# A change to a kernel

A Trainium2 kernel in raw Bass. Each change is traced through the code before it is run; then its result is given, and at the end why.

## The inputs

From the reference program:

~~~python
kernel_name = 'mk_adaln_d2_jaxref_r8_19e8a1'
~~~

The reference program's inputs, by name, type and shape:

~~~text
L0_attn_x: float32 [1, 2048, 128]
L0_attn_ln_w: float32 [4, 128]
L0_attn_ln_b: float32 [4, 128]
L0_attn_log_dt: float32 [4, 128]
L0_attn_A_re_log: float32 [4, 128, 32]
L0_attn_A_im: float32 [4, 128, 32]
L0_attn_C_re: float32 [4, 128, 32]
L0_attn_C_im: float32 [4, 128, 32]
L0_attn_D_skip: float32 [4, 128]
L0_attn_W_out: float32 [4, 256, 128]
L0_attn_b_out: float32 [4, 256]
L0_ffn_P_w: float32 [64, 128]
L0_ffn_U1: float32 [12, 64]
L0_ffn_U2: float32 [12, 64]
L0_ffn_U3: float32 [12, 64]
L0_ffn_W1: float32 [12, 512, 128]
L0_ffn_W2: float32 [12, 128, 512]
L0_ffn_b2: float32 [12, 128]
L0_c: float32 [1, 128]
L0_wmod: float32 [128, 768]
L1_attn_Wq: float32 [128, 128]
L1_attn_Wf: float32 [128, 128]
L1_attn_Wi: float32 [128, 128]
L1_attn_Wo: float32 [128, 128]
L1_ffn_wqkv: float32 [2, 128, 1536]
L1_ffn_q_scale: float32 [2, 64]
L1_ffn_k_scale: float32 [2, 64]
L1_ffn_wo: float32 [2, 512, 128]
L1_ffn_ln_g: float32 [2, 128]
L1_ffn_ln_b: float32 [2, 128]
L1_ffn_w1: float32 [2, 128, 682]
L1_ffn_b1: float32 [2, 682]
L1_ffn_w2: float32 [2, 341, 128]
L1_ffn_b2: float32 [2, 128]
L1_c: float32 [1, 128]
L1_wmod: float32 [128, 768]
~~~

## The kernel

This version passes the check below. Parts that the changes do not touch are left out, as marked.

~~~python
import math
from contextlib import ExitStack
import numpy as np
import concourse.bass as bass
from concourse import mybir
STAGE = "full"
F32 = mybir.dt.float32
F32R = mybir.dt.float32r
ALU = mybir.AluOpType
ACT = mybir.ActivationFunctionType
AX = mybir.AxisListType
P = 128
N_TOK = 2048
TILES = N_TOK // P
BLOCKS = N_TOK // 512
EPS_LN = 1e-5
S4_LAYERS = 4
MODES = 32
GROUPS = P // MODES
HG = P // GROUPS
CHUNK = 64
# ... lines 22 to 31 left out
PIECES = 4
PIECE = HG // PIECES
# ... lines 34 to 36 left out
AHEAD = 3
LIN_HEADS, LIN_DIM = 16, 8
DEPTH, HEADS, HEAD_DIM, WINDOW = 2, 8, 64, 64
FF = int(P * 4 * 2 / 3)
FF_CHUNKS = [(0, P), (P, P), (2 * P, FF - 2 * P)]
KEYS = WINDOW + P
QK_SCALE = 8.0
MASKED = -1e30
def rotary_tables():
    half = np.arange(0, HEAD_DIM, 2, dtype=np.float32)
    inv = (1.0 / 10000.0 ** (half / HEAD_DIM)).astype(np.float32)
    t = np.arange(N_TOK, dtype=np.float32)
    freqs = (t[:, None] * inv[None, :]).astype(np.float32).astype(np.float64)
    base = (half.astype(np.float64) + 0.4 * HEAD_DIM) / (1.4 * HEAD_DIM)
    power = (t.astype(np.float64) - N_TOK // 2) / float(WINDOW // 2)
    scale = base[None, :] ** power[:, None]
    cos, sin = np.cos(freqs), np.sin(freqs)
    two = lambda a, b: np.concatenate([a, b], axis=1).astype(np.float32)
# ... lines 55 to 63 left out
class Chain:
    def __init__(self, engine, semaphore):
        self.engine, self.semaphore = engine, semaphore
        self.n = self.base = self.seen = 0
    def mark(self, instruction):
        instruction.then_inc(self.semaphore, 1)
        self.seen += 1
        self.n = self.base + self.seen
    def wait(self):
        self.engine.wait_ge(self.semaphore, self.n)
# ... lines 74 to 78 left out
        self.base, self.seen = step * per_step + self.start, 0
        self.n = self.base
    def leave(self, steps):
        assert self.seen == self.per_step, (self.seen, self.per_step)
        self.n = self.base = self.start + steps * self.per_step
        self.seen = 0
def program(nc, dram, out, stage):
    ctx = ExitStack()
    with ctx:
        sems = {}
        def sem(name):
            if name not in sems:
                sems[name] = ctx.enter_context(nc.semaphore(name))
            return sems[name]
# ... lines 93 to 106 left out
        bank = [ctx.enter_context(nc.psum_tensor(f"bank{i}", [P, 512], F32)) for i in range(8)]
# ... lines 108 to 119 left out
        top = [0]
        def keep(*dims, parts=P):
            n = int(np.prod(dims))
            for start, end, tensor in stretches:
                if top[0] < end < top[0] + n:
                    top[0] = end
            at = top[0]
            top[0] += n
            return carve(at, *dims, parts=parts)
# ... lines 129 to 131 left out
        hT = keep(N_TOK)
# ... lines 133 to 136 left out
        mod = keep(12)
        one_plus = keep(12)
# ... lines 139 to 152 left out
        top[0] = phase_base = KEPT
# ... lines 154 to 163 left out
        z_tok = keep(TILES, P)
# ... lines 165 to 193 left out
        top[0] = phase_base
# ... lines 195 to 211 left out
        top[0] = at_shares
        moe_norm = keep(TILES, P)
# ... lines 214 to 220 left out
        top8 = keep(TILES * ROUTERS, 8)
# ... lines 222 to 241 stand in the diff
        wo_sb = keep(4, P)
        wf1_sb = keep(2 * FF)
        wf2_sb = keep(3, P)
        cols = keep(9)
        qk_rows = keep(4, HEAD_DIM)
        mask_sb = keep(KEYS)
        norms = keep(TILES, 2, HEADS)
        inv_norm = keep(TILES, 2, HEADS)
        row_max = keep(2, HEADS)
        row_scale = keep(2, HEADS)
# ... lines 252 to 258 stand in the diff
        v_tok = keep(TILES, 512)
        v_low = keep(TILES, 256, parts=HEAD_DIM)
        at_work = top[0]
        scaled = keep(4, TILES, HEAD_DIM)
        q_rot = keep(2, 512)
        k_rot = keep(2, 512)
        rot_tmp = keep(4, 512)
        squares = keep(4, 512)
        top[0] = at_work
        scores = keep(2 * HEADS, KEYS)
        probs_own = keep(2 * HEADS, P)
        probs_before = keep(2 * HEADS * WINDOW)
        probsT = keep(3 * 4, P)
        oT = keep(4, 512)
# ... lines 273 to 278 stand in the diff
        LN_A, LN_B, LN_C, LN_D = 0, 1 + S4_LAYERS, 2 + S4_LAYERS, 3 + S4_LAYERS
# ... lines 280 to 289 stand in the diff
                last.then_inc(sem("ln_tokens"), 1)
        def ln_pe_back(pe, n, normed):
            for b in range(BLOCKS):
                pe.wait_ge(sem("ln_normed" if b < 2 else "ln_normed_act"), going_back(n) * 2 + b % 2 + 1)
                for t in range(4):
                    c = 4 * b + t
                    last = nc.tensor.transpose(bank[4 + b][:, t * P:(t + 1) * P], normed[:, c, :], ident)
                last.then_inc(sem("ln_back"), 1)
        def ln_dve_stats(dve, n):
            for half in range(2):
# ... lines 300 to 304 left out
                dve.wait_ge(sem("ln_stats"), n * TILES + 8 * (half + 1))
# ... lines 306 to 312 stand in the diff
                for t in range(4):
                    c = 4 * b + t
                    last = nc.vector.tensor_scalar(normed[:, c, :], bank[b][:, t * P:(t + 1) * P],
# ... lines 316 to 321 stand in the diff
                tiles = slice(8 * half, 8 * half + 8)
                pool.wait_ge(sem("ln_aggr"), n * TILES + 8 * (half + 1))
                G_.tensor_tensor(var_eps[:, tiles], mean_var[:, tiles, 1], eps_col[:, tiles], ALU.add).then_inc(sem("ln_eps"), 1)
                if half and shared:
                    G_.tensor_tensor(neg_mean, mean_var[:, tiles, 0], neg_one, ALU.mult)
                pool.wait_ge(sem("ln_eps"), n * 2 + half + 1)
                G_.tensor_tensor(rstd[:, tiles], var_eps[:, tiles], neg_half[:, tiles], ALU.pow).then_inc(sem("ln_rstd"), 1)
# ... lines 329 to 335 stand in the diff
                    c = 4 * b + t
# ... lines 337 to 348 stand in the diff
            dve.wait_ge(sem("s4_exps"), G + 1)
# ... lines 350 to 352 left out
            V.tensor_tensor(mag, dta[:, 0, :].unsqueeze(2).to_broadcast([P, HG, NEAR]),
                            expo[:, 0:NEAR].unsqueeze(1).to_broadcast([P, HG, NEAR]), ALU.mult).then_inc(sem("s4_marg"), 1)
# ... lines 355 to 409 left out
        def s4_dve_layer(dve, chain, L, more):
# ... lines 411 to 463 left out
            for b in range(BLOCKS):
                dve.wait_ge(sem("s4_sig"), L * BLOCKS + b + 1)
                sl = slice(512 * b, 512 * b + 512)
                link(V.scalar_tensor_tensor(glu_sig[:, sl], bank[4 + 2 * (b % 2)][:, :], b_out[:, 0:1],
                                            glu_sig[:, sl], ALU.add, ALU.mult))
# ... lines 469 to 475 stand in the diff
                T.matmul(bank[4 + k][0:GROUPS, :], sel[:, 0, :], k_re[:, PIECE * k:PIECE * (k + 1), :], start=True, stop=False)
# ... lines 477 to 483 left out
            pe.sem_inc(sem("turn"), 1)
            for q in range(HG // 2):
# ... lines 486 to 489 left out
                pe.sem_inc(sem("turn"), 1)
# ... lines 491 to 517 left out
                    pe.wait_ge(sem("s4_h"), L * BLOCKS + b - 1)
# ... lines 519 to 522 left out
        def s4_act_magnitudes(act, G):
            A = nc.scalar
# ... lines 525 to 532 left out
        def s4_act_sines(act, G, which, done):
            A = nc.scalar
# ... lines 535 to 541 left out
        def s4_act_layer(act, L, more):
            A = nc.scalar
            if more:
                s4_act_magnitudes(act, L + 1)
            for k in range(PIECES):
                act.wait_ge(sem("s4_k_ps"), L * (PIECES + 1) + k + 1)
                src = bank[4 + k][0:GROUPS, :].rearrange("p (a b) -> p a b", a=PIECE)
# ... lines 549 to 608 left out
        def s4_sp_layer(sp, L, first, more):
            whole = (lambda x: x) if isinstance(L, int) else sp.snap
            one, rows, k_out = whole(L + 1), whole((L + 1) * (PIECES + 1)), whole(L * 16 + 16)
# ... lines 612 to 619 left out
                sp.wait_ge(sem("s4_h"), h)
# ... lines 621 to 626 left out
            for ri, src in ((0, pow_re), (1, pow_im)):
                for g in range(GROUPS):
                    at = CHUNK + MODES * ri
                    sp.dma_start(tp[at:at + MODES, HG * g:HG * (g + 1), :], src[32 * g:32 * g + 32]).then_inc(sem("s4_pow_moved"), 16)
            sp.wait_ge(sem("s4_k_rows"), rows)
# ... lines 632 to 635 left out
            for g in range(GROUPS):
                src = bass.AP(tensor=k_pad.tensor, offset=g * HG * 2 * CHUNK, ap=[[1, CHUNK], [2 * CHUNK, HG], [1, CHUNK]])
                sp.dma_start(tp[0:CHUNK, HG * g:HG * (g + 1), :], src).then_inc(sem("s4_toep_in"), 16)
            sp.wait_ge(sem("s4_u"), one)
            turn()
            for ri, src in ((0, u_re), (1, u_im)):
                for g in range(GROUPS):
                    at = CHUNK + MODES * ri
# ... lines 644 to 650 stand in the diff
            act.wait_ge(sem("moe_shifted"), 1)
            A.activation(weight, logit, ACT.Exp).then_inc(sem("moe_exp"), 1)
            act.wait_ge(sem("moe_w2_in"), 16)
            for e in range(EXPERTS):
                A.activation(w2_high_s[:, e], w2_low[:, e], ACT.Copy).then_inc(sem("moe_w2_high"), 1)
            def high(b, e):
                act.wait_ge(sem("moe_raw"), b * EXPERTS + e + 1)
                A.activation(x_high_s[:, e % AHEAD, :], x_low[:, e % AHEAD, :], ACT.Copy).then_inc(sem("moe_x_high"), 1)
            def block_of_tokens(b, more):
                for e in range(AHEAD, EXPERTS):
                    high(b, e)
                for m in range(HID_CHUNKS):
                    act.wait_ge(sem("moe_h"), b * HID_CHUNKS + m + 1)
                    A.activation(hid_low[:, m, :], bank[m][:, :], ACT.Gelu)
                    A.activation(hid_high_s[:, m, :], bank[m][:, :], ACT.Gelu).then_inc(sem("moe_hid_high"), 1)
                if more:
                    for e in range(AHEAD):
                        high(b + 1, e)
            for e in range(AHEAD):
                high(0, e)
            with act.Fori(0, BLOCKS - 1) as b:
                block_of_tokens(b, more=True)
# ... lines 673 to 679 stand in the diff
            groups = TILES * ROUTERS
# ... lines 681 to 697 left out
            V.tensor_tensor(g3(logit), g3(logit), top8[:, :, 0:1].to_broadcast(wide), ALU.subtract).then_inc(sem("moe_shifted"), 1)
# ... lines 699 to 702 left out
            link(V.tensor_tensor(above, above, equal, ALU.add))
            dve.wait_ge(sem("moe_exp"), 1)
            link(V.tensor_tensor(weight, weight, above, ALU.mult))
            link(V.tensor_reduce(total, g3(weight), AX.X, ALU.add))
            link(V.reciprocal(total, total))
            V.tensor_tensor(g3(weight), g3(weight), total.unsqueeze(2).to_broadcast(wide), ALU.mult).then_inc(sem("moe_weight"), 1)
# ... lines 709 to 723 stand in the diff
                V.tensor_tensor(x_low[:, e % AHEAD, :], hT[:, cols], share1[:, e, :], ALU.mult).then_inc(sem("moe_raw"), 1)
            def low(b, e):
                dve.wait_ge(sem("moe_x_high"), b * EXPERTS + e + 1)
                V.tensor_tensor(x_low_s[:, e % AHEAD, :], x_low[:, e % AHEAD, :], x_high_s[:, e % AHEAD, :],
                                ALU.subtract).then_inc(sem("moe_x_low"), 1)
            def block_of_tokens(b, more):
                for e in range(AHEAD, EXPERTS):
# ... lines 731 to 734 left out
                dve.sem_inc(sem("moe_share_free1"), 1)
# ... lines 736 to 739 left out
                dve.wait_ge(sem("moe_share_in2"), b * 16 + 16)
# ... lines 741 to 758 left out
                cols = slice(512 * b, 512 * b + 512) if isinstance(b, int) else bass.ts(b, 512)
# ... lines 760 to 769 left out
            chain.leave(BLOCKS - 1)
            block_of_tokens(BLOCKS - 1, more=False)
        def moe_pe(pe):
            T = nc.tensor
            pe.wait_ge(sem("x_s4"), BLOCKS)
            ln_pe_tokens(pe, xT)
# ... lines 776 to 782 stand in the diff
                pe.wait_ge(sem("moe_addr"), c // 4 + 1)
# ... lines 784 to 798 left out
            with pe.Fori(0, BLOCKS) as b:
                for e in range(EXPERTS):
                    pe.wait_ge(sem("moe_x_low"), b * EXPERTS + e + 1)
                    for m in range(HID_CHUNKS):
                        cols = slice(m * P, (m + 1) * P)
# ... lines 804 to 825 left out
                for e in range(2, EXPERTS):
                    pe.wait_ge(sem("moe_y_read"), b * EXPERTS + e + 1)
                    for m in range(HID_CHUNKS):
                        last = output(e, m)
# ... lines 830 to 836 stand in the diff
                    c, j = 2 * k + i // 2, i % 2
                    last = A.activation(soft[:, c, j, :], bank[k][:, i * P:(i + 1) * P], ACT.Exp,
                                        bias=neg_max[:, c, j:j + 1], accum_out=soft_sum[:, c, j:j + 1])
                last.then_inc(sem("gla_exp"), 1)
            for b in range(BLOCKS):
                act.wait_ge(sem("gla_T_ps"), 2 * b + 2)
                sl = slice(512 * b, 512 * b + 512)
                A.activation(keepT[:, sl], bank[2 * b % 8 + 1][:, :], ACT.Copy)
# ... lines 845 to 851 stand in the diff
                                bank[k][:, :].rearrange("p (i d) -> p i d", i=4), AX.X, ALU.max,
                                negate=True).then_inc(sem("gla_max"), 1)
            for k in range(8):
                dve.wait_ge(sem("gla_exp"), k + 1)
                two = slice(2 * k, 2 * k + 2)
                link(V.reciprocal(soft_sum[:, two, :], soft_sum[:, two, :]))
                link(V.tensor_scalar(soft_sum[:, two, 0:1], soft_sum[:, two, 0:1], LIN_DIM ** -0.5, None, ALU.mult))
# ... lines 859 to 861 left out
            for b in range(BLOCKS):
                dve.wait_ge(sem("gla_T_ps"), 2 * b + 1)
                V.tensor_copy(qT[:, 512 * b:512 * b + 512], bank[2 * b % 8][:, :]).then_inc(sem("gla_q"), 1)
            dve.wait_ge(sem("gla_k"), BLOCKS)
            for v in range(LIN_DIM):
                i = v % 2
                for b in range(BLOCKS):
                    dve.wait_ge(sem("gla_v_ps"), BLOCKS * v + b + 1)
                    sl = slice(512 * b, 512 * b + 512)
                    V.tensor_tensor(kv[i][:, sl], bank[b][:, :], kT[:, sl], ALU.mult).then_inc(sem("gla_kv"), 1)
# ... lines 872 to 874 left out
                V.tensor_tensor_scan(state[i], keepT, kv[i], 0.0, ALU.mult, ALU.add).then_inc(sem("gla_state"), 1)
            for b in range(BLOCKS):
                dve.wait_ge(sem("gla_o_ps"), b + 1)
                sl = slice(512 * b, 512 * b + 512)
                V.scalar_tensor_tensor(xT[:, sl], bank[4 + b][:, :], gate[:, 8:9], xT[:, sl], ALU.mult, ALU.add).then_inc(sem("gla_x"), 1)
        def gla_pe(pe):
            T = nc.tensor
            pe.wait_ge(sem("moe_x"), BLOCKS + 1)
# ... lines 883 to 889 stand in the diff
                    last.then_inc(sem("gla_logit_ps"), 1)
# ... lines 891 to 897 left out
            def values(v):
                for b in range(BLOCKS):
                    if v:
                        pe.wait_ge(sem("gla_kv"), BLOCKS * (v - 1) + b + 1)
                    T.matmul(bank[b][:, :], wi_sb[:, v, :], hT[:, 512 * b:512 * b + 512], start=True, stop=True).then_inc(sem("gla_v_ps"), 1)
# ... lines 903 to 905 left out
            for v in range(LIN_DIM):
# ... lines 907 to 909 left out
                for b in range(BLOCKS):
                    last = T.matmul(bank[4 + b][:, :], wo8_sb[:, v, :], read[v % 2][:, 512 * b:512 * b + 512],
                                    start=(v == 0), stop=(v == LIN_DIM - 1))
                    if v == LIN_DIM - 1:
                        last.then_inc(sem("gla_o_ps"), 1)
                if v < LIN_DIM - 1:
                    last.then_inc(sem("gla_read_used"), 1)
        PROJECTED = ((0, 1, 2), (3, 6, 7))
# ... lines 918 to 924 stand in the diff
                        q, k, v = PROJECTED[c % 2]
# ... lines 926 to 928 left out
                        A.activation(squares[:, 2 * (c % 2)], bank[q][:, :], ACT.Square).then_inc(sem("ff_sq"), 1)
                        A.activation(squares[:, 2 * (c % 2) + 1], bank[k][:, :], ACT.Square).then_inc(sem("ff_sq"), 1)
                    if c:
                        act.wait_ge(sem("ff_norm2"), L * TILES + c)
                        A.activation(norms[:, c - 1], norms[:, c - 1], ACT.Sqrt).then_inc(sem("ff_norm"), 1)
                    if c < TILES:
# ... lines 935 to 937 left out
                        A.activation(v_tok[:, c, :], bank[v][:, :], ACT.Copy).then_inc(sem("ff_v"), 1)
# ... lines 939 to 943 left out
                def exponentials(c):
                    act.wait_ge(sem("at_bias"), L * TILES + c + 1)
                    first = WINDOW if c == 0 else 0
                    for h in range(HEADS):
                        i = HEADS * (c % 2) + h
                        A.activation(scores[:, i, first:KEYS], scores[:, i, first:KEYS], ACT.Exp,
                                     scale=row_scale[:, c % 2, h:h + 1], bias=row_bias[:, c % 2, h:h + 1],
                                     accum_out=row_sum[:, c % 2, h:h + 1]).then_inc(sem("at_exp"), 1)
                exponentials(0)
                for c in range(TILES):
                    if c + 1 < TILES:
                        exponentials(c + 1)
                    act.wait_ge(sem("at_PT_ps"), L * 3 * TILES + 3 * c + 3)
                    A.activation(probsT[:, 4:8, :], bank[4][:, :].rearrange("p (a b) -> p a b", a=4), ACT.Copy).then_inc(sem("at_PT_act"), 1)
                    act.wait_ge(sem("at_o_ps"), L * TILES + c + 1)
                    if c % 4 == 0 and c:
# ... lines 960 to 970 stand in the diff
                        k = n * b + i
                        act.wait_ge(sem("ff_ag_ps"), L * n * BLOCKS + k + 1)
                        if b:
# ... lines 974 to 988 stand in the diff
                V.tensor_copy(sT[HEAD_DIM:P, 1:N_TOK], hT[HEAD_DIM:P, 0:N_TOK - 1]).then_inc(sem(name), 1)
            with dve.Fori(0, DEPTH) as L:
                chain.body(L, FF_DVE_LINKS)
                shift("ff_s")
                dve.wait_ge(sem("ff_tables"), L + 1)
                for c in range(TILES + 1):
                    i = c % 2
                    for j, dst in ((0, q_rot), (1, k_rot)):
                        if c < TILES:
# ... lines 998 to 1000 left out
                            src = bank[PROJECTED[i][j]]
                            row = scaled[:, 2 * j, c, :].unsqueeze(1).to_broadcast([P, HEADS, HEAD_DIM])
                            V.tensor_tensor(dst[:, i].rearrange("p (h d) -> p h d", h=HEADS),
                                            src[:, :].rearrange("p (h d) -> p h d", h=HEADS), row, ALU.mult)
                            row = scaled[:, 2 * j + 1, c, :].rearrange("p (s d) -> p s d", s=2).unsqueeze(1).to_broadcast([P, HEADS, 2, HEAD_DIM // 2])
                            V.tensor_tensor(rot_tmp[:, 2 * i + j].rearrange("p (h s d) -> p h s d", h=HEADS, s=2),
                                            src[:, :].rearrange("p (h s d) -> p h s d", h=HEADS, s=2)[:, :, ::-1, :],
                                            row, ALU.mult).then_inc(sem("ff_rot"), 1)
                        if j == 1 and c:
                            dve.wait_ge(sem("ff_norm"), L * TILES + c)
                            V.reciprocal(inv_norm[:, c - 1], norms[:, c - 1]).then_inc(sem("ff_inv"), 1)
# ... lines 1012 to 1016 left out
                dve.wait_ge(sem("ff_inv"), L * TILES + TILES)
                dve.sem_inc(sem("ff_wqkv_free"), 1)
                def masked(c, ks):
                    i = c % 2
                    first = WINDOW if c == 0 else 0
                    if c >= 2:
                        dve.wait_ge(sem("at_P"), L * TILES + c - 1)
# ... lines 1024 to 1030 left out
                def maxima(c):
                    i = c % 2
                    first = WINDOW if c == 0 else 0
# ... lines 1034 to 1040 left out
                        dve.wait_ge(sem("at_P"), L * TILES + c - 1)
                    V.reciprocal(row_inv[:, c % 2], row_sum[:, c % 2]).then_inc(sem("at_inv"), 1)
# ... lines 1043 to 1051 left out
                for c in range(TILES):
# ... lines 1053 to 1055 left out
                        dve.wait_ge(sem("at_PT_ps"), L * 3 * TILES + 3 * c + k + 1)
# ... lines 1057 to 1066 left out
                    V.tensor_copy(oT[HEAD_DIM:P, :, (c % 4) * P:(c % 4 + 1) * P],
                                  bank[7][HEAD_DIM:P, :].rearrange("p (j t) -> p j t", j=4)).then_inc(sem("at_o_odd"), 1)
                    if c % 4 == 0 and c:
                        attended(c // 4 - 1)
                attended(BLOCKS - 1)
                dve.wait_ge(sem("at_h"), L * BLOCKS + BLOCKS)
# ... lines 1073 to 1079 stand in the diff
                    sl = slice(512 * b, 512 * b + 512)
                    V.scalar_tensor_tensor(hT[:, sl], bank[4 + b % 2][:, :], cols[:, 6:7], hT[:, sl], ALU.add, ALU.add).then_inc(sem("ff_x"), 1)
                for b in range(BLOCKS):
                    for i, (at, size) in enumerate(FF_CHUNKS):
                        k = n * b + i
                        dve.wait_ge(sem("ff_gelu"), L * n * BLOCKS + k + 1)
                        V.scalar_tensor_tensor(ff_h[0:size, n * (b % 2) + i, :], bank[FF_BANKS[i][0]][0:size, :], cols[0:size, i:i + 1],
                                               ff_g[0:size, i, :], ALU.add, ALU.mult).then_inc(sem("ff_act"), 1)
# ... lines 1088 to 1091 left out
                dve.sem_inc(sem("ff_w_free"), 1)
            chain.leave(DEPTH)
            for b in range(BLOCKS):
                sl = slice(512 * b, 512 * b + 512)
                V.scalar_tensor_tensor(xT[:, sl], hT[:, sl], gate[:, 11:12], xT[:, sl], ALU.mult, ALU.add).then_inc(sem("x_ff"), 1)
        def ff_pe(pe):
            T = nc.tensor
# ... lines 1099 to 1105 stand in the diff
                def project(c):
                    q, k, v = PROJECTED[c % 2]
                    if c >= 2:
                        pe.wait_ge(sem("ff_rot"), L * 2 * TILES + 2 * (c - 1))
# ... lines 1110 to 1128 left out
                def score(c, ks):
                    first = WINDOW if c == 0 else 0
# ... lines 1131 to 1147 left out
                    last.then_inc(sem("at_PT_ps"), 1)
# ... lines 1149 to 1153 left out
                for c in range(TILES):
# ... lines 1155 to 1159 left out
                    pe.wait_ge(sem("at_P"), L * TILES + c + 1)
# ... lines 1161 to 1174 left out
                    for m in range(HEADS // 2):
# ... lines 1176 to 1181 left out
                        if c:
                            T.matmul(even, v_low[:, c - 1, HEAD_DIM * m:HEAD_DIM * (m + 1)], probsT[0:WINDOW, 8 + m, :], start=False, stop=True)
                            last = T.matmul(odd, v_tok[HEAD_DIM:P, c - 1, P * m + HEAD_DIM:P * (m + 1)], probsT[WINDOW:P, 8 + m, :], start=False, stop=True)
# ... lines 1185 to 1188 left out
                pe.wait_ge(sem("ff_s2"), L + 1)
# ... lines 1190 to 1196 stand in the diff
                        pe.wait_ge(sem("ff_x"), L * BLOCKS + b - 1)
                    for i, (at, size) in enumerate(FF_CHUNKS):
                        last = T.matmul(bank[4 + b % 2][:, :], wf2_sb[0:size, i, :], ff_h[0:size, n * (b % 2) + i, :],
# ... lines 1200 to 1205 stand in the diff
                        if b:
                            pe.wait_ge(sem("ff_act"), L * n * BLOCKS + n * (b - 1) + i + 1)
                        T.matmul(bank[g_bank][0:size, :], wf1_sb[:, FF + at:FF + at + size], rhs, start=True, stop=True)
                        T.matmul(bank[a_bank][0:size, :], wf1_sb[:, at:at + size], rhs,
                                 start=True, stop=True).then_inc(sem("ff_ag_ps"), 1)
                        if b and i == 1:
# ... lines 1212 to 1215 left out
        def _(sp):
# ... lines 1217 to 1221 left out
            sp.dma_start(expo, dram["expo"].to_broadcast([P, N_EXP])).then_inc(sem("s4_consts_in"), 16)
# ... lines 1223 to 1229 left out
            if stage != "s4d":
                sp.wait_ge(sem("x_s4"), BLOCKS)
                for dst, name in ((pw_sb, "pw"), (u_sb, "u"), (b2_sb, "b2")):
                    sp.dma_start(dst, dram[name]).then_inc(sem("moe_consts_in"), 16)
# ... lines 1234 to 1238 left out
                with sp.Fori(0, BLOCKS) as b:
                    free = sp.snap(b + 1)
                    for r, (dst, name) in enumerate(((share1, "1"), (share2, "2"))):
# ... lines 1242 to 1254 stand in the diff
                    sp.wait_ge(sem("ff_wqkv_free"), one)
                    sp.sem_inc(sem("turn"), 1)
                    sp.dma_start(wqkv_sb, dram["wqkv"][L]).then_inc(sem("ff_wqkv_in"), 16)
                    sp.dma_start(qk_rows, dram["qk_rows"][L]).then_inc(sem("ff_wqkv_in"), 16)
                    sp.wait_ge(sem("ff_tables_free"), one)
                    sp.sem_inc(sem("turn"), 1)
                    sp.dma_start(scaled, dram["tables"]).then_inc(sem("ff_wqkv_in"), 16)
                    sp.wait_ge(sem("ff_w_free"), one)
                    sp.sem_inc(sem("turn"), 1)
                    for dst, name in ((wo_sb, "wo"), (wf1_sb, "wf1"), (wf2_sb, "wf2"), (cols, "cols")):
                        sp.dma_start(dst, dram[name][L]).then_inc(sem("ff_w_in"), 16)
            sp.wait_ge(sem("result"), BLOCKS)
            sp.dma_start(out.rearrange("o (c i) d -> i (o c) d", i=P), ff_norm).then_inc(sem("stored"), 16)
            sp.wait_ge(sem("stored"), 16)
        @block.gpsimd
        def _(pool):
# ... lines 1271 to 1288 left out
            ln_pool(pool, LN_S4 + S4_LAYERS - 1, shared=False)
            if stage != "s4d":
                ln_pool(pool, LN_B, shared=True)
                for w_high_s, w_low, w_low_s, n in ((w1_high_s, w1_low, w1_low_s, "1"), (w2_high_s, w2_low, w2_low_s, "2")):
                    for e in range(EXPERTS):
                        pool.wait_ge(sem(f"moe_w{n}_high"), e + 1)
# ... lines 1295 to 1300 stand in the diff
                    if v >= 2:
                        pool.wait_ge(sem("gla_read_used"), v - 1)
# ... lines 1303 to 1341 stand in the diff
            nc.scalar.activation(cond_sig, cond, ACT.Sigmoid).then_inc(sem("cond_sig"), 1)
            act.wait_ge(sem("mod_ready"), 1)
            s4_act_magnitudes(act, 0)
# ... lines 1345 to 1351 stand in the diff
            if stage != "s4d":
                moe_act(act)
            if stage not in ("s4d", "moe"):
                gla_act(act)
            if stage == "full":
                ff_act(act)
            for b in range(BLOCKS):
                act.wait_ge(sem("result_ps"), b + 1)
                nc.scalar.activation(ff_norm[:, 4 * b:4 * b + 4, :], bank[b][:, :].rearrange("p (a b) -> p a b", a=4), ACT.Copy).then_inc(sem("result"), 1)
        @block.vector
        def _(dve):
# ... lines 1363 to 1370 left out
            link(V.tensor_copy(mod, bank[7][:, 0:12]))
            V.tensor_scalar(mod_sign, mod, 0.0, 2.0, ALU.is_ge, ALU.mult)
            V.tensor_scalar(one_plus, mod, 1.0, None, ALU.add)
            link(V.scalar_tensor_tensor(mod_abs, mod, -1.0, mod, ALU.mult, ALU.max))
            link(V.tensor_scalar(mod_abs, mod_abs, 0.25, None, ALU.max))
# ... lines 1376 to 1382 stand in the diff
            with dve.Fori(0, S4_LAYERS - 1) as L:
                chain.body(L, S4_DVE_LINKS)
                s4_dve_layer(dve, chain, L, more=True)
            chain.leave(S4_LAYERS - 1)
            s4_dve_layer(dve, chain, S4_LAYERS - 1, more=False)
            dve.wait_ge(sem("s4_h"), S4_LAYERS * BLOCKS)
            for b in range(BLOCKS):
                sl = slice(512 * b, 512 * b + 512)
                V.scalar_tensor_tensor(xT[:, sl], hT[:, sl], gate[:, 2:3], xT[:, sl], ALU.mult, ALU.add).then_inc(sem("x_s4"), 1)
# ... lines 1392 to 1399 left out
        def _(pe):
# ... lines 1401 to 1410 left out
            pe.wait_ge(sem("mod_ready"), 1)
# ... lines 1412 to 1430 left out
def kernel(**inputs):
# ... lines 1432 to 1457 left out
    qk_rows = np.stack([qs, swap(qs), ks, swap(ks)], axis=1)
    b1 = arr("L1_ffn_b1")
    cols = np.zeros((DEPTH, P, 9), np.float32)
# ... lines 1461 to 1497 left out
~~~

## The check

Each version is built for the chip and then run in the instruction-level simulator with its race detector on. The run must end, and the outputs must be finite and agree with the reference within bounds. A version can fail by a data race, a semaphore race, a deadlock, NaN or inf, wrong values, a read of memory that it has not written, or a refusal by the build. The simulator fills memory that was never written with NaN and refuses most reads of bytes that still belong to an earlier tile.

## Change 1, to the kernel above

~~~diff
--- before.py
+++ after.py
@@ -222,20 +222,6 @@
         room = keep(TILES * ROUTERS)
         total = keep(TILES * ROUTERS)
         top[0] = phase_base
-        gla_norm = keep(TILES, P)
-        wqf_sb = keep(2 * P)
-        wi_sb = keep(LIN_DIM, P)
-        wo8_sb = keep(LIN_DIM, P)
-        soft = keep(TILES, 2, P)
-        neg_max = keep(TILES, 2)
-        soft_sum = keep(TILES, 2)
-        qT = keep(N_TOK)
-        keepT = keep(N_TOK)
-        kT = keep(N_TOK)
-        kv = [keep(N_TOK) for _ in range(2)]
-        state = [keep(N_TOK) for _ in range(2)]
-        read = [keep(N_TOK) for _ in range(2)]
-        top[0] = phase_base
         sT = keep(N_TOK)
         nT = sT
         wqkv_sb = keep(3 * HEADS * HEAD_DIM)
@@ -252,7 +238,7 @@
         row_bias = keep(2, HEADS)
         row_sum = keep(2, HEADS)
         row_inv = keep(2, HEADS)
-        at_heads = top[0]
+        after_weights = at_heads = top[0]
         qhT = keep(4, N_TOK)
         khT = keep(4, N_TOK)
         ff_norm = carve(at_heads, TILES, P)
@@ -273,6 +259,21 @@
         top[0] = at_work + 4 * TILES * HEAD_DIM
         ff_g = keep(3, 512)
         ff_h = keep(6, 512)
+        top[0] = after_weights
+        gla_norm = keep(TILES, P)
+        wqf_sb = keep(2 * P)
+        wi_sb = keep(LIN_DIM, P)
+        wo8_sb = keep(LIN_DIM, P)
+        soft = keep(TILES, 2, P)
+        neg_max = keep(TILES, 2)
+        soft_sum = keep(TILES, 2)
+        qT = keep(N_TOK)
+        keepT = keep(N_TOK)
+        kT = keep(N_TOK)
+        kv = [keep(N_TOK) for _ in range(2)]
+        state = [keep(N_TOK) for _ in range(2)]
+        read = [keep(N_TOK) for _ in range(2)]
+        assert top[0] <= at_work
         share_d = nc.dram_tensor("share_d", [ROUTERS * EXPERTS, N_TOK], F32, kind="Internal").ap()
         k_pad = nc.dram_tensor("k_pad", [P, 2 * CHUNK], F32, kind="Internal").ap()
         block = ctx.enter_context(nc.Block())
@@ -280,10 +281,10 @@
         LN_S4, LN_FF = 1, 4 + S4_LAYERS
         def going_back(n):
             return n if isinstance(n, int) and n == LN_A else n - S4_LAYERS
-        def ln_pe_tokens(pe, src, written=None, base=0):
+        def ln_pe_tokens(pe, src, written=None):
             for b in range(BLOCKS):
                 if written is not None:
-                    pe.wait_ge(sem(written), base + b + 1)
+                    written(b)
                 for t in range(4):
                     c = 4 * b + t
                     last = nc.tensor.transpose(bank[b][:, t * P:(t + 1) * P], src[:, c * P:(c + 1) * P], ident)
@@ -306,7 +307,7 @@
                 nc.vector.memset(turn_mark[:, half:half + 1], 0.0)
                 for c in range(8 * half, 8 * half + 8):
                     nc.vector.bn_aggr(mean_var[:, c, :], stats[:, c, :]).then_inc(sem("ln_aggr"), 1)
-        def ln_dve(dve, n, normed):
+        def ln_dve(dve, n, normed, dst, scale, bias):
             ln_dve_stats(dve, n)
             dve.wait_ge(sem("ln_rstd"), n * 2 + 1)
             for b in range(2):
@@ -316,6 +317,10 @@
                                                    mean_var[:, c, 0:1], rstd[:, c:c + 1],
                                                    ALU.subtract, ALU.mult)
                 last.then_inc(sem("ln_normed"), 1)
+            for b in range(2):
+                dve.wait_ge(sem("ln_back"), going_back(n) * BLOCKS + b + 1)
+                nc.vector.tensor_scalar(dst[:, 512 * b:512 * b + 512], bank[4 + b][:, :], scale, bias,
+                                        ALU.mult, ALU.add).then_inc(sem("ln_out_dve"), 1)
         def ln_pool(pool, n, shared):
             G_ = nc.gpsimd
             for half in range(2):
@@ -329,7 +334,7 @@
             if shared:
                 pool.wait_ge(sem("ln_rstd"), n * 2 + 2)
                 G_.tensor_tensor(shift, neg_mean, rstd[:, tiles], ALU.mult).then_inc(sem("ln_shift"), 1)
-        def ln_act_normalise(act, n, normed):
+        def ln_act(act, n, normed, dst, scale, bias):
             act.wait_ge(sem("ln_shift"), going_back(n) + 1)
             for b in (2, 3):
                 for t in range(4):
@@ -337,12 +342,13 @@
                     last = nc.scalar.activation(normed[:, c, :], bank[b][:, t * P:(t + 1) * P], ACT.Identity,
                                                 bias=shift[:, c - 8:c - 7], scale=rstd[:, c:c + 1])
                 last.then_inc(sem("ln_normed_act"), 1)
-        def ln_act(act, n, normed, out_name, dst, scale, bias):
-            ln_act_normalise(act, n, normed)
-            for b in range(BLOCKS):
+            for b in (2, 3):
                 act.wait_ge(sem("ln_back"), going_back(n) * BLOCKS + b + 1)
                 nc.scalar.activation(dst[:, 512 * b:512 * b + 512], bank[4 + b][:, :], ACT.Identity,
-                                     bias=bias, scale=scale).then_inc(sem(out_name), 1)
+                                     bias=bias, scale=scale).then_inc(sem("ln_out_act"), 1)
+        def ln_out(engine, n, blocks):
+            for b in blocks:
+                engine.wait_ge(sem("ln_out_dve" if b < 2 else "ln_out_act"), going_back(n) * 2 + b % 2 + 1)
         CLOSE, FAR = slice(0, NEAR), slice(NEAR, N_EXP)
         def s4_dve_angles(dve, G):
             V = nc.vector
@@ -469,7 +475,8 @@
                 V.tensor_tensor(hT[:, sl], hT[:, sl], glu_sig[:, sl], ALU.add).then_inc(sem("s4_h"), 1)
         def s4_pe_layer(pe, L, first):
             T = nc.tensor
-            ln_pe_tokens(pe, hT, "ln_out" if first else "s4_h", 0 if first else (L - 1) * BLOCKS)
+            ln_pe_tokens(pe, hT, (lambda b: ln_out(pe, LN_A, (b,))) if first else
+                         (lambda b: pe.wait_ge(sem("s4_h"), (L - 1) * BLOCKS + b + 1)))
             pe.wait_ge(sem("s4_k_re"), L + 1)
             pe.wait_ge(sem("s4_k_im"), L + 1)
             for k in range(PIECES):
@@ -644,7 +651,7 @@
                     sp.dma_start(zu[at:at + MODES, HG * g:HG * (g + 1), :], src[32 * g:32 * g + 32]).then_inc(sem("s4_u_moved"), 16)
         def moe_act(act):
             A = nc.scalar
-            ln_act(act, LN_B, moe_norm, "ln_out", hT, one_plus[:, 4:5], mod[:, 3:4])
+            ln_act(act, LN_B, moe_norm, hT, one_plus[:, 4:5], mod[:, 3:4])
             act.wait_ge(sem("moe_w1_in"), 16)
             for e in range(EXPERTS):
                 A.activation(w1_high_s[:, e, :], w1_low[:, e, :], ACT.Copy).then_inc(sem("moe_w1_high"), 1)
@@ -673,7 +680,7 @@
             block_of_tokens(BLOCKS - 1, more=False)
         def moe_dve(dve, link):
             V = nc.vector
-            ln_dve(dve, LN_B, moe_norm)
+            ln_dve(dve, LN_B, moe_norm, hT, one_plus[:, 4:5], mod[:, 3:4])
             link(V.memset(fresh, 1.0))
             g3 = lambda t: t.rearrange("p c (r e) -> p (c r) e", r=ROUTERS)
             flat = lambda t: t.rearrange("p c e -> p (c e)")
@@ -709,15 +716,15 @@
             for b in range(BLOCKS):
                 dve.wait_ge(sem("moe_wT_ps"), b + 1)
                 V.tensor_copy(weightT[:, 512 * b:512 * b + 512], bank[b][0:36, :]).then_inc(sem("moe_wT"), 1)
-            dve.wait_ge(sem("ln_out"), 2 * BLOCKS)
+            ln_out(dve, LN_B, range(BLOCKS))
         def moe_dve_blocks(dve, chain):
             V = nc.vector
             for name, n in (("moe_share_free1", 1), ("moe_share_free2", 1), ("moe_y_read", 2), ("moe_x", 1)):
                 dve.sem_inc(sem(name), n)
             def raw(b, e):
                 n = b * EXPERTS + e
-                if e == 0:
-                    dve.wait_ge(sem("moe_share_in1"), b * 16 + 16)
+                if e in (0, AHEAD):
+                    dve.wait_ge(sem("moe_share_in1" if e else "moe_share_in0"), b * 16 + 16)
                 if not isinstance(n, int) or n >= AHEAD:
                     dve.wait_ge(sem("moe_x_used"), n - AHEAD + 1)
                 cols = slice(512 * b, 512 * b + 512) if isinstance(b, int) else bass.ts(b, 512)
@@ -776,7 +783,7 @@
             ln_pe_back(pe, LN_B, moe_norm)
             pe.wait_ge(sem("moe_consts_in"), 48)
             for b in range(BLOCKS):
-                pe.wait_ge(sem("ln_out"), BLOCKS + b + 1)
+                ln_out(pe, LN_B, (b,))
                 T.matmul(bank[b][0:ADDR, :], pw_sb, hT[:, 512 * b:512 * b + 512], start=True, stop=True).then_inc(sem("moe_addr_ps"), 1)
             half = TILES // 2
             for c in range(TILES):
@@ -830,7 +837,7 @@
                     last.then_inc(sem("moe_y_ps"), 1)
         def gla_act(act):
             A = nc.scalar
-            ln_act(act, LN_C, gla_norm, "ln_out", hT, one_plus[:, 7:8], mod[:, 6:7])
+            ln_act(act, LN_C, gla_norm, hT, one_plus[:, 7:8], mod[:, 6:7])
             for k in range(8):
                 act.wait_ge(sem("gla_max"), k + 1)
                 for i in range(4):
@@ -845,7 +852,9 @@
                 A.activation(kT[:, sl], bank[2 * b % 8 + 1][:, :], ACT.Copy, scale=-1.0, bias=1.0).then_inc(sem("gla_k"), 1)
         def gla_dve(dve, link):
             V = nc.vector
-            ln_dve(dve, LN_C, gla_norm)
+            for name in ("ff_wqkv_free", "ff_w_free", "ff_tables_free"):
+                dve.sem_inc(sem(name), 1)
+            ln_dve(dve, LN_C, gla_norm, hT, one_plus[:, 7:8], mod[:, 6:7])
             for k in range(8):
                 dve.wait_ge(sem("gla_logit_ps"), k + 1)
                 V.tensor_reduce(neg_max[:, 2 * k:2 * k + 2, :].rearrange("p c j -> p (c j)"),
@@ -883,7 +892,7 @@
             ln_pe_tokens(pe, xT)
             ln_pe_back(pe, LN_C, gla_norm)
             pe.wait_ge(sem("gla_w_in"), 48)
-            pe.wait_ge(sem("ln_out"), 3 * BLOCKS)
+            ln_out(pe, LN_C, range(BLOCKS))
             for c in range(TILES):
                 last = T.matmul(bank[c // 2][:, 256 * (c % 2):256 * (c % 2) + 256], hT[:, c * P:(c + 1) * P], wqf_sb, start=True, stop=True)
                 if c % 2:
@@ -918,7 +927,7 @@
         FF_BANKS = ((0, 1), (2, 3), (6, 7))
         def ff_act(act):
             A = nc.scalar
-            ln_act(act, LN_D, ff_norm, "ln_out", hT, one_plus[:, 10:11], mod[:, 9:10])
+            ln_act(act, LN_D, ff_norm, hT, one_plus[:, 10:11], mod[:, 9:10])
             with act.Fori(0, DEPTH) as L:
                 for c in range(TILES + 1):
                     if c < TILES:
@@ -960,11 +969,7 @@
                         act.wait_ge(sem("at_wo_ps"), L * BLOCKS + c // 4)
                     A.activation(oT[0:HEAD_DIM, :, (c % 4) * P:(c % 4 + 1) * P], bank[6][0:HEAD_DIM, :].rearrange("p (j t) -> p j t", j=4),
                                  ACT.Copy).then_inc(sem("at_o_even"), 1)
-                ln_act_normalise(act, LN_FF + L, ff_norm)
-                for b in range(BLOCKS):
-                    act.wait_ge(sem("ln_back"), (LN_FF - S4_LAYERS) * BLOCKS + L * BLOCKS + b + 1)
-                    A.activation(nT[:, 512 * b:512 * b + 512], bank[4 + b][:, :], ACT.Identity, bias=cols[:, 8:9],
-                                 scale=cols[:, 7:8]).then_inc(sem("ff_nT"), 1)
+                ln_act(act, LN_FF + L, ff_norm, nT, cols[:, 7:8], cols[:, 8:9])
                 n = len(FF_CHUNKS)
                 for b in range(BLOCKS):
                     for i, (at, size) in enumerate(FF_CHUNKS):
@@ -974,15 +979,44 @@
                             act.wait_ge(sem("ff_act"), L * n * BLOCKS + k - n + 1)
                         A.activation(ff_g[0:size, i, :], bank[FF_BANKS[i][1]][0:size, :], ACT.Gelu,
                                      bias=cols[0:size, 3 + i:4 + i]).then_inc(sem("ff_gelu"), 1)
+        def ff_pool_tables(pool, L):
+            pool.wait_ge(sem("ff_wqkv_in"), L * 48 + 48)
+            for i in range(4):
+                row = qk_rows[:, i, :].unsqueeze(1).to_broadcast([P, TILES, HEAD_DIM])
+                last = nc.gpsimd.tensor_tensor(scaled[:, i], scaled[:, i], row, ALU.mult)
+            last.then_inc(sem("ff_tables"), 1)
+        def ff_pool_layer(pool, chain, L):
+            for c in range(TILES + 1):
+                if c:
+                    pool.wait_ge(sem("ff_inv"), L * TILES + c)
+                    chain.wait()
+                    k8 = k_rot[:, (c - 1) % 2].rearrange("p (h d) -> p h d", h=HEADS)
+                    nc.gpsimd.tensor_tensor(k8, k8, inv_norm[:, c - 1, 1, :].unsqueeze(2).to_broadcast([P, HEADS, HEAD_DIM]),
+                                            ALU.mult).then_inc(sem("ff_k"), 1)
+                if c < TILES:
+                    i = c % 2
+                    pool.wait_ge(sem("ff_rot"), L * 2 * TILES + 2 * c + 1)
+                    nc.gpsimd.tensor_tensor(q_rot[:, i], q_rot[:, i], rot_tmp[:, 2 * i], ALU.add).then_inc(sem("ff_q"), 1)
+                    pool.wait_ge(sem("ff_rot"), L * 2 * TILES + 2 * c + 2)
+                    chain.mark(nc.gpsimd.tensor_tensor(k_rot[:, i], k_rot[:, i], rot_tmp[:, 2 * i + 1], ALU.add))
+            for c in range(TILES):
+                pool.wait_ge(sem("at_inv"), L * TILES + c + 1)
+                if c >= 2:
+                    pool.wait_ge(sem("at_PT_ps"), L * 3 * TILES + 3 * (c - 1))
+                two = slice(HEADS * (c % 2), HEADS * (c % 2 + 1))
+                inv = lambda n: row_inv[:, c % 2].unsqueeze(2).to_broadcast([P, HEADS, n])
+                if c:
+                    nc.gpsimd.tensor_tensor(probs_before.rearrange("p (h j) -> p h j", j=WINDOW)[:, two],
+                                            scores[:, two, 0:WINDOW], inv(WINDOW), ALU.mult)
+                nc.gpsimd.tensor_tensor(probs_own[:, two], scores[:, two, WINDOW:KEYS], inv(P),
+                                        ALU.mult).then_inc(sem("at_P"), 1)
+            ln_pool(pool, LN_FF + L, shared=True)
         def ff_dve(dve, chain):
             V = nc.vector
             link = chain.link
-            ln_dve(dve, LN_D, ff_norm)
+            ln_dve(dve, LN_D, ff_norm, hT, one_plus[:, 10:11], mod[:, 9:10])
             dve.wait_ge(sem("ff_consts_in"), 16)
-            dve.wait_ge(sem("ln_out"), 4 * BLOCKS)
-            dve.sem_inc(sem("ff_wqkv_free"), 1)
-            dve.sem_inc(sem("ff_w_free"), 1)
-            dve.sem_inc(sem("ff_tables_free"), 1)
+            ln_out(dve, LN_D, range(BLOCKS))
             def shift(name):
                 V.memset(sT[HEAD_DIM:P, 0:1], 0.0)
                 V.tensor_copy(sT[0:HEAD_DIM, :], hT[0:HEAD_DIM, :])
@@ -1073,7 +1107,7 @@
                 dve.wait_ge(sem("at_o_even"), L * TILES + TILES)
                 dve.sem_inc(sem("ff_tables_free"), 1)
                 shift("ff_s2")
-                ln_dve(dve, LN_FF + L, ff_norm)
+                ln_dve(dve, LN_FF + L, ff_norm, nT, cols[:, 7:8], cols[:, 8:9])
                 n = len(FF_CHUNKS)
                 def fed(b):
                     dve.wait_ge(sem("ff_y_ps"), L * BLOCKS + b + 1)
@@ -1099,7 +1133,7 @@
             pe.wait_ge(sem("gla_x"), BLOCKS)
             ln_pe_tokens(pe, xT)
             ln_pe_back(pe, LN_D, ff_norm)
-            pe.wait_ge(sem("ln_out"), 4 * BLOCKS)
+            ln_out(pe, LN_D, range(BLOCKS))
             with pe.Fori(0, DEPTH) as L:
                 pe.wait_ge(sem("ff_s"), L + 1)
                 pe.wait_ge(sem("ff_wqkv_in"), L * 48 + 48)
@@ -1190,7 +1224,6 @@
                 ln_pe_tokens(pe, sT)
                 ln_pe_back(pe, LN_FF + L, ff_norm)
                 n = len(FF_CHUNKS)
-                pe.wait_ge(sem("ff_nT"), L * BLOCKS + BLOCKS)
                 def feed(b):
                     pe.wait_ge(sem("ff_act"), L * n * BLOCKS + n * (b + 1))
                     if b >= 2:
@@ -1200,6 +1233,7 @@
                                         start=(i == 0), stop=(i == n - 1))
                     last.then_inc(sem("ff_y_ps"), 1)
                 for b in range(BLOCKS):
+                    ln_out(pe, LN_FF + L, (b,))
                     rhs = nT[:, 512 * b:512 * b + 512]
                     for i, (at, size) in enumerate(FF_CHUNKS):
                         a_bank, g_bank = FF_BANKS[i]
@@ -1242,13 +1276,16 @@
                         sp.wait_ge(sem("moe_share_free" + name), free)
                         sp.sem_inc(sem("turn"), 1)
                         rows = share_d[(r + 1) * EXPERTS:(r + 2) * EXPERTS, bass.ts(b, 512)]
-                        sp.dma_start(dst, rows.partition_broadcast(P)).then_inc(sem("moe_share_in" + name), 16)
+                        if r == 0:
+                            sp.dma_start(dst[:, 0:AHEAD], rows[0:AHEAD].partition_broadcast(P)).then_inc(sem("moe_share_in0"), 16)
+                            sp.dma_start(dst[:, AHEAD:], rows[AHEAD:].partition_broadcast(P)).then_inc(sem("moe_share_in1"), 16)
+                        else:
+                            sp.dma_start(dst, rows.partition_broadcast(P)).then_inc(sem("moe_share_in2"), 16)
             if stage not in ("s4d", "moe"):
                 sp.wait_ge(sem("moe_x"), BLOCKS + 1)
                 for dst, name in ((wqf_sb, "wqf"), (wi_sb, "wi"), (wo8_sb, "wo8")):
                     sp.dma_start(dst, dram[name]).then_inc(sem("gla_w_in"), 16)
             if stage == "full":
-                sp.wait_ge(sem("gla_x"), BLOCKS)
                 sp.dma_start(mask_sb, dram["mask"]).then_inc(sem("ff_consts_in"), 16)
                 with sp.Fori(0, DEPTH) as L:
                     one = sp.snap(L + 1)
@@ -1295,6 +1332,8 @@
                         nc.gpsimd.tensor_tensor(w_low_s[:, e], w_low[:, e], w_high_s[:, e], ALU.subtract).then_inc(sem(f"moe_w{n}_low"), 1)
             if stage not in ("s4d", "moe"):
                 ln_pool(pool, LN_C, shared=True)
+                if stage == "full":
+                    ff_pool_tables(pool, 0)
                 for v in range(LIN_DIM):
                     i = v % 2
                     pool.wait_ge(sem("gla_state"), v + 1)
@@ -1303,39 +1342,12 @@
                     nc.gpsimd.tensor_tensor(read[i], state[i], qT, ALU.mult).then_inc(sem("gla_read"), 1)
             if stage == "full":
                 ln_pool(pool, LN_D, shared=True)
-                with pool.Fori(0, DEPTH) as L:
+                with pool.Fori(0, DEPTH - 1) as L:
                     chain.body(L, TILES)
-                    pool.wait_ge(sem("ff_wqkv_in"), L * 48 + 48)
-                    for i in range(4):
-                        row = qk_rows[:, i, :].unsqueeze(1).to_broadcast([P, TILES, HEAD_DIM])
-                        last = nc.gpsimd.tensor_tensor(scaled[:, i], scaled[:, i], row, ALU.mult)
-                    last.then_inc(sem("ff_tables"), 1)
-                    for c in range(TILES + 1):
-                        if c:
-                            pool.wait_ge(sem("ff_inv"), L * TILES + c)
-                            chain.wait()
-                            k8 = k_rot[:, (c - 1) % 2].rearrange("p (h d) -> p h d", h=HEADS)
-                            nc.gpsimd.tensor_tensor(k8, k8, inv_norm[:, c - 1, 1, :].unsqueeze(2).to_broadcast([P, HEADS, HEAD_DIM]),
-                                                    ALU.mult).then_inc(sem("ff_k"), 1)
-                        if c < TILES:
-                            i = c % 2
-                            pool.wait_ge(sem("ff_rot"), L * 2 * TILES + 2 * c + 1)
-                            nc.gpsimd.tensor_tensor(q_rot[:, i], q_rot[:, i], rot_tmp[:, 2 * i], ALU.add).then_inc(sem("ff_q"), 1)
-                            pool.wait_ge(sem("ff_rot"), L * 2 * TILES + 2 * c + 2)
-                            chain.mark(nc.gpsimd.tensor_tensor(k_rot[:, i], k_rot[:, i], rot_tmp[:, 2 * i + 1], ALU.add))
-                    for c in range(TILES):
-                        pool.wait_ge(sem("at_inv"), L * TILES + c + 1)
-                        if c >= 2:
-                            pool.wait_ge(sem("at_PT_ps"), L * 3 * TILES + 3 * (c - 1))
-                        two = slice(HEADS * (c % 2), HEADS * (c % 2 + 1))
-                        inv = lambda n: row_inv[:, c % 2].unsqueeze(2).to_broadcast([P, HEADS, n])
-                        if c:
-                            nc.gpsimd.tensor_tensor(probs_before.rearrange("p (h j) -> p h j", j=WINDOW)[:, two],
-                                                    scores[:, two, 0:WINDOW], inv(WINDOW), ALU.mult)
-                        nc.gpsimd.tensor_tensor(probs_own[:, two], scores[:, two, WINDOW:KEYS], inv(P),
-                                                ALU.mult).then_inc(sem("at_P"), 1)
-                    ln_pool(pool, LN_FF + L, shared=True)
-                chain.leave(DEPTH)
+                    ff_pool_layer(pool, chain, L)
+                    ff_pool_tables(pool, L + 1)
+                chain.leave(DEPTH - 1)
+                ff_pool_layer(pool, chain, DEPTH - 1)
         @block.scalar
         def _(act):
             act.wait_ge(sem("consts_in"), 48)
@@ -1345,7 +1357,7 @@
             s4_act_decay(act, 0)
             s4_act_sines(act, 0, CLOSE, "s4_sin")
             s4_act_sines(act, 0, FAR, "s4_sin_far")
-            ln_act(act, LN_A, z_tok, "ln_out", hT, one_plus[:, 1:2], mod[:, 0:1])
+            ln_act(act, LN_A, z_tok, hT, one_plus[:, 1:2], mod[:, 0:1])
             with act.Fori(0, S4_LAYERS - 1) as L:
                 s4_act_layer(act, L, more=True)
             s4_act_layer(act, S4_LAYERS - 1, more=False)
@@ -1376,7 +1388,8 @@
             V.scalar_tensor_tensor(gate, mod_sign, -1.0, mod_abs, ALU.add, ALU.mult).then_inc(sem("mod_ready"), 1)
             dve.wait_ge(sem("s4_zero_out"), 16)
             dve.wait_ge(sem("s4_consts_in"), 32)
-            ln_dve(dve, LN_A, z_tok)
+            dve.wait_ge(sem("mod_ready"), 1)
+            ln_dve(dve, LN_A, z_tok, hT, one_plus[:, 1:2], mod[:, 0:1])
             s4_dve_angles(dve, 0)
             s4_dve_reduce(dve, chain, 0)
             s4_dve_powers(dve, chain, 0)
~~~

### Trace

1. The diff in order.
   - Layout: the GLA buffers move from `phase_base` to `after_weights`, with `assert top[0] <= at_work`.
   - `ln_pe_tokens`: takes a callable for its wait.
   - `ln_dve`: also writes `dst` blocks 0 and 1 from banks 4 and 5, and increments `ln_out_dve`.
   - `ln_act`: writes only blocks 2 and 3, from banks 6 and 7, and increments `ln_out_act`.
   - `ln_out`: waits for chosen blocks.
   - S4, MoE and GLA callers: new waits and arguments.
   - MoE share: the load is split into `moe_share_in0` and `moe_share_in1`.
   - `gla_dve`: releases the FF weight semaphores early.
   - FF: the `ff_nT` wait goes, and a per-block `ln_out(pe, LN_FF + L, (b,))` comes in.
   - SP: the `gla_x` wait goes.
   - Pool: the tables for L=0 are computed before the GLA loop, and the FF loop is peeled.
   - Vector block: waits for `mod_ready` before LN_A.

2. Does the GLA layout fit? `gla_norm` 2048, `wqf_sb` 256, two weights 2048, `soft` 4096, `neg_max` and `soft_sum` 64, `qT`/`keepT`/`kT` 6144, and six more rows 12288 sum to 26944 words. From `at_heads` to `at_work` come `qhT` 8192, `khT` 8192, `v_tok` 8192 and `v_low` 4096, which is 28672. The assertion has 1728 words to spare, apart from jumps at stretch ends, whose table is left out.

3. Can the early FF loads hit live data? SP first waits for `moe_x` at `BLOCKS + 1`, so the MoE is over. Targets `wqkv_sb` through `cols` lie below `after_weights`, and `scaled` begins at `at_work`. GLA sits between them. `ff_norm` shares its start with `gla_norm`, whose readers (the LN_C transposes) finished before `gla_x`. No overlap remains.

4. Do the semaphores for those loads still count right? `gla_dve` adds 1 to each `*_free`, and SP needs `L+1`, so 1 at L=0. Three loads bring `ff_wqkv_in` to 48, and `ff_pool_tables(pool, 0)` waits for 48. At L=1 it waits for 96. That needs `ff_tables_free` 2, raised by DVE after `at_o_even` of L=0. Pool has by then issued every `at_P` of L=0, so no cycle forms.

5. The Pool chain: `chain.body(L, TILES)` covers one trip with 16 marks, so `leave(1)` asserts 16 == 16 and sets the base to start+16. The peeled layer marks from start+17 on, and each `chain.wait()` uses the current `n`. Consistent.

6. The MoE share split: `raw(b, 0)` waits for `moe_share_in0` at 16b+16 and `raw(b, AHEAD)` for `moe_share_in1` at the same count. Each semaphore gets 16 per block, from the slices `0:AHEAD` and `AHEAD:`. The first three experts read only the first slice. The position of `raw(b + 1, ...)` against `moe_share_free1` is left out, but that order is not touched.

7. The LN counters: `going_back` gives 0 for LN_A, 1 for LN_B (5), 2 for LN_C, 3 for LN_D and 4+L for LN_FF+L. Each LN adds 2 to `ln_out_dve` and 2 to `ln_out_act`. For LN_D block 3 the wait is `ln_out_act` at 3\*2+1+1 = 8, after four LNs of two. Correct. The new `mod_ready` wait on DVE covers its own writes of `one_plus` and `mod`.

8. May DVE overwrite `nT`, which is `sT`? PE transposes all of `sT` in `ln_pe_tokens` before it starts `ln_pe_back`. DVE waits for `ln_back`, and the skill page on TensorE has matmuls completing in program order. The reads of `sT` are over before the write.

9. Who may reuse the PSUM banks the LN output stage reads? `ln_pe_back` writes bank `4 + b`, so block 2 sits in bank 6 and block 3 in bank 7. ACT empties both: `nc.scalar.activation(dst[:, 512 * b:512 * b + 512], bank[4 + b][:, :], ...)` for `b in (2, 3)`.
   - LN_C and LN_D: PE waits for `range(BLOCKS)`, so all four banks are free.
   - LN_A and LN_B: PE waits per block, but the matmul or transpose behind each wait targets `bank[b]`, 0 to 3. Those were consumed before the back transposes, since `ln_pe_back` waits for `ln_normed` and `ln_normed_act`. Block 3's wait then comes before anything later on PE.

10. The same question for LN_FF+L. Formerly PE did `pe.wait_ge(sem("ff_nT"), L * BLOCKS + BLOCKS)`, which put every ACT read of banks 4 to 7 before the feed-forward matmuls. Now, at L=0, b=0, PE waits through `ln_out` for `ln_out_dve` at 4\*2+0+1 = 9. That says only that DVE has read bank 4. Then:
   - i=0 writes banks 1 and 0;
   - i=1 writes banks 3 and 2;
   - i=2 has `FF_BANKS[2] = (6, 7)`: `T.matmul(bank[g_bank][0:size, ...])` writes bank 7, and the next writes bank 6, with size 341-256 = 85 partitions.

11. Is there another wait in between? `if b:` skips the `ff_act` wait at b=0, and `if b and i == 1` skips the feed. ACT's increments for blocks 2 and 3 go to `ln_out_act`, which PE first checks at b=2. The neighbouring `ff_gelu` and `ff_act` chain does not reach PE at b=0 either. ACT waits for `ln_back` 4\*4+3 = 19 and 20, which orders PE's transposes before ACT's reads, but nothing orders ACT's reads before PE's later writes.

12. Schedule at b=0: DVE can finish block 0 while PE transposes blocks 1 to 3. PE then issues four matmuls and reaches banks 7 and 6 while ACT is reading, or has not begun to read, those banks. The Trainium skill on PSUM says a TensorE write and a ScalarE read of one bank and quadrant at once is a collision, and the hardware does not arbitrate. If the write lands first, blocks 2 and 3 of `nT` take wrong data. The accesses share partitions 0 to 84, and on no schedule does an edge order them.

13. At b=1 PE waits for `ff_act` of b=0 at i=2, which follows ACT's Gelu and so ACT's LN reads. That protects only the second round. Banks 4 and 5 in `feed` come after the `ln_out` waits of b=0 and b=1, so they are sound.

14. Weighing: the layout, early loads, peeled Pool loop and counters close. The one fault is the missing order between ACT's reads of banks 6 and 7 and PE's first-block writes in FF. Nothing in it blocks an engine, and the race detector should report the unordered pair before values are compared. The forecast is a data race on PSUM.

Verdict before the run: it fails with a data race (chance of passing: 4 in 100).

### Result

The version failed with a data race.

~~~text
PsumBankConflict: PSUM bank conflict (core 0): PE WRITE(bank6) and the earlier Activation READ(bank6) both use PSUM bank 6, partitions 0-31, and nothing orders them: the earlier instruction is Activation instruction #631 and engine PE is only synchronized with Activation instructions through #630.
Prior Instruction I-1938 : ACT Activation wait:S[ln_back]>=R[Activation_tmp_1935] out=[dt.float32@main_set+1024:[[32768, 128], [1, 512]]] in=[dt.float32@bank6_set:[[512, 128], [1, 512]], dt.float32@main_set+5170:[[32768, 128], [1, 1]], dt.float32@main_set+5169:[[32768, 128], [1, 1]], 0] func=ActivationFunctionType.Identity  update:S[ln_out_act]++1
Current Instruction I-7575 :  PE Matmult out=[dt.float32@bank6_set:[[512, 85], [1, 512]]] in=[dt.float32@main_set:[[32768, 128], [1, 512]], dt.float32@main_set+4352:[[32768, 128], [1, 85]]] start_tensor_calc=True stop_tensor_calc=True tile_size=(128, 128) tile_position=(0, 0)  update:S[ff_ag_ps]++1
~~~

## Trying a fix

Trace steps 10 and 11 found it: Activation #631 reads bank6 with `main_set+1024`, block 2 of `nT`, as output; PE's 85-partition write is chunk i=2 at b=0. Missing is an `ln_out_act` wait for blocks 2 and 3 before banks 7 and 6 are written.

~~~diff
--- before.py
+++ after.py
@@ -1240,4 +1240,6 @@
                         if b:
                             pe.wait_ge(sem("ff_act"), L * n * BLOCKS + n * (b - 1) + i + 1)
+                        elif i == 2:
+                            ln_out(pe, LN_FF + L, (2, 3))
                         T.matmul(bank[g_bank][0:size, :], wf1_sb[:, FF + at:FF + at + size], rhs, start=True, stop=True)
                         T.matmul(bank[a_bank][0:size, :], wf1_sb[:, at:at + size], rhs,
~~~

At L=0 the new waits ask `ln_out_act` for 9 and 10, the increments after ACT's reads of banks 6 and 7; at L=1 they ask for 11 and 12. ACT needs only `ln_back` for those reads, already raised by PE, so no cycle forms. Chunks 0 and 1 still start on block 0 alone. What remains is a fault in the peeled second layer that the first message hid; the trace's counts speak against one. Chance of passing: 88 in 100.

The patched version passed the check.

The pass bears out the cause and shows no further fault in the simulator; the patched version was not run on a chip. The patch cures the fault: both ACT reads end before the third chunk's matmuls write banks 7 and 6. The overlap of block 0's third chunk with those reads, which it removes, was the fault itself, and PE's later `ln_out` waits at b=2 and b=3 are then already met. Chunks 0 and 1 keep the per-block start.

## Why change 1 failed

The rule is in the Trainium skill on PSUM: two engines at once on one bank and quadrant collide, and the hardware does not arbitrate. Before the change, `pe.wait_ge(sem("ff_nT"), L * BLOCKS + BLOCKS)` protected these lines by placing all four ACT reads ahead of any feed-forward matmul. A chip would be exposed to an error status, wrong reads, or overwritten inputs to `nT`, depending on timing (not run).

The trace in hindsight. Steps 10 and 11 decided it, and both hold; step 12 drew the consequence. The message confirms the bank 6 half. The bank 7 pair of step 10 is not named by the message; it follows from the code, and the same added wait covers it. Two closings leaned on left-out lines: the stretch table in step 2 and the place of later `raw` calls in step 6. The patched version keeps the layout, early loads, split share and peeled Pool loop and passes, so those doubts are settled for the simulator only.

To carry over. When a wait for all blocks is split into per-block waits, list every PSUM bank the following matmuls write, and check that some wait orders each write after the other engines' earlier accesses to that bank and quadrant, not just after the operand being read is ready.
